# A change to a kernel

A Trainium2 kernel in raw Bass. Each change is traced through the code before it is run; then its result is given, and at the end why.

## The inputs

From the reference program:

~~~python
kernel_name = 'mk_seq_preln_d1_jaxref_r8_a2981b'
_drawn_inputs = setup_inputs
def setup_inputs(seed: int=0):
    np.random.seed(seed)
    _w = jnp.asarray
    def _L0_attn_setup():
        import jax, jax.numpy as jnp
        import numpy as np
        D_K, D_MODEL, NUM_HEADS = (64, 128, 16)
        def _xavier(key, shape):
            fan_in, fan_out = (shape[-2], shape[-1])
            limit = float(np.sqrt(6.0 / (fan_in + fan_out)))
            return jax.random.uniform(key, shape, jnp.float32, -limit, limit)
        key = jax.random.key(seed)
        kx, kq, kk, kv, ko = jax.random.split(key, 5)
        x = jax.random.normal(kx, (2, 256, D_MODEL), dtype=jnp.float32)
        w_q = _xavier(kq, (NUM_HEADS, D_MODEL, D_K))
        w_k = _xavier(kk, (NUM_HEADS, D_MODEL, D_K))
        w_v = _xavier(kv, (NUM_HEADS, D_MODEL, D_K))
        w_o = _xavier(ko, (NUM_HEADS * D_K, D_MODEL))
        return {'x': x, 'w_q': w_q, 'w_k': w_k, 'w_v': w_v, 'w_o': w_o}
    _L0_attn_in = _L0_attn_setup()
    def _L0_ffn_setup():
        import math
        import jax, jax.numpy as jnp
        import numpy as np
        B, S, D, F, E = (8, 256, 128, 512, 8)
        CAPACITY_FACTOR = 1.0
        key = jax.random.key(seed)
        k1, k2, k3, k4 = jax.random.split(key, 4)
        x = jax.random.normal(k1, (B, S, D), dtype=jnp.float32)
        Wr = jax.random.normal(k2, (D, E), dtype=jnp.float32) * (1.0 / math.sqrt(D))
        W1 = jax.random.normal(k3, (E, D, F), dtype=jnp.float32) * (1.0 / math.sqrt(D))
        W2 = jax.random.normal(k4, (E, F, D), dtype=jnp.float32) * (1.0 / math.sqrt(F))
        return {'x': x, 'Wr': Wr, 'W1': W1, 'W2': W2}
    _L0_ffn_in = _L0_ffn_setup()
    _d = {'L0_attn_x': _L0_attn_in['x'], 'L0_attn_w_q': _L0_attn_in['w_q'], 'L0_attn_w_k': _L0_attn_in['w_k'], 'L0_attn_w_v': _L0_attn_in['w_v'], 'L0_attn_w_o': _L0_attn_in['w_o'], 'L0_ffn_Wr': _L0_ffn_in['Wr'], 'L0_ffn_W1': _L0_ffn_in['W1'], 'L0_ffn_W2': _L0_ffn_in['W2']}
    _x0 = _d['L0_attn_x']
    _d['L0_attn_x'] = jax.random.normal(jax.random.fold_in(jax.random.key(seed), 1), (4, 1024, 128), dtype=_x0.dtype)
    del _x0
    return _d
def setup_inputs(seed=0):
    import zlib
    import numpy as np
    out = dict(_drawn_inputs(seed))
    spreads = {}
    factors = {}
    for name, (base, spread) in spreads.items():
        noise = np.random.default_rng([zlib.crc32(name.encode()), seed]).standard_normal(out[name].shape)
        drawn = base * np.exp(spread * noise) if base else spread * noise
        out[name] = jnp.asarray(drawn.astype(out[name].dtype))
    for name, factor in factors.items():
        out[name] = (out[name] * factor).astype(out[name].dtype)
    return out
~~~

## The kernel

This version passes the check below. Parts that the changes do not touch are left out, as marked.

~~~python
from contextlib import ExitStack
import concourse.bass as bass
from concourse import mybir
F32 = mybir.dt.float32
F32R = mybir.dt.float32r
I32 = mybir.dt.int32
U32 = mybir.dt.uint32
BF16 = mybir.dt.bfloat16
ALU = mybir.AluOpType
ACT = mybir.ActivationFunctionType
AX_X = mybir.AxisListType.X
P = 128
HALF = 512
EPS = 1e-5
OCTS = 4
def block_kernel(nc, x_in, w_q, w_k, w_v, w_o, w_r, w_1, w_2, out):
    B, S, D = x_in.shape
    H, _, DK = w_q.shape
    E, _, F = w_1.shape
    T = B * S
    TT = T // P
    QT = S // P
    KT = S // P
    HT = HALF // P
    PAIRS = B * H // 2
    HALVES = 2 * PAIRS
    HP = H // 2
    CAP = -(-T // E)
    FC = F // P
    ST = CAP // P
# ... lines 31 to 33 left out
    assert D == P and 2 * DK == P and 2 * HALF == S and CAP == HALF and PAIRS % 2 == 0 and KT == 8
# ... lines 35 to 40 left out
    W = D + 2
    slots_d = nc.dram_tensor("tokens_by_slot", (E * CAP, W), F32, kind="Internal").ap()
    out_rows = out.rearrange("b s d -> (b s) d")
    with ExitStack() as ctx:
        def sb(name, shape, dt=F32):
            return ctx.enter_context(nc.sbuf_tensor(name, shape, dt))
        def sem(name):
            return ctx.enter_context(nc.semaphore(name))
        x2 = sb("x2", [P, TT * W])[:, :].rearrange("p (t w) -> p t w", w=W)
        ring = sb("ring", [P, KT * S])
        ident = sb("ident", [P, P])
# ... lines 52 to 56 left out
        h_rows = sb("h_rows", [P, QT, D])
# ... lines 58 to 68 left out
        with ExitStack() as later:
            def sb_later(name, shape, dt=F32):
                return later.enter_context(nc.sbuf_tensor(name, shape, dt))
            w1_sb = sb_later("w1", [P, E * F])
            w2_sb = sb_later("w2", [P, FC * E * D])
            w1_high, w1_low = (sb_later(n, [P, E * F], F32R) for n in ("w1_high", "w1_low"))
            xeT_high, xeT_low = ([sb_later(f"{n}{i}", [P, HALF], F32R) for i in range(2)]
                                 for n in ("xeT_high", "xeT_low"))
            rT = [sb_later(f"rT{i}", [P, FC * HALF]) for i in range(2)]
            ye = [sb_later(f"ye{i}", [P, HALF]) for i in range(2)]
        keysA = [[sb(f"keysA{i}{p}", [P, S], F32R) for p in range(2)] for i in range(2)]
        queriesA = [[sb(f"queriesA{i}{p}", [P, S], F32R) for p in range(2)] for i in range(2)]
        keysB = [[sb(f"keysB{i}{p}", [KC, S], F32R) for p in range(2)] for i in range(2)]
        queriesB = [[sb(f"queriesB{i}{p}", [KC, S], F32R) for p in range(2)] for i in range(2)]
        hT = sb("hT", [P, 2 * S])
        h2T = hT[:, 0:S]
        wst = [sb(f"wst{i}", [P, 6 * DK]) for i in range(2)]
        wo = [sb(f"wo{i}", [P, D]) for i in range(3)]
        h_high, h_low = (sb(n, [P, S], F32R) for n in ("h_high", "h_low"))
        w_high, w_low = ([sb(f"{n}{i}", [P, 4 * DK], F32R) for i in range(2)] for n in ("w_high", "w_low"))
        qk_high, qk_rest = ([sb(f"{n}{i}", [P, HALF], F32R) for i in range(2)] for n in ("qk_high", "qk_rest"))
        V = sb("V", [P, 5 * KT * P])
        wv = sb("wv", [P, 4 * P])
        wv_high, wv_low = (sb(n, [P, 4 * P], F32R) for n in ("wv_high", "wv_low"))
        acc = [sb(f"acc{i}", [P, S]) for i in range(2)]
# ... lines 94 to 99 stand in the diff
        XE = min(E, KT * S // (ST * W))
        def xe(e):
            at = (e % XE) * ST * W
            return ring[:, at:at + ST * W].rearrange("p (n w) -> p n w", w=W)
        def P_tile(kt, p):
            at = (2 * kt + p) * HALF
            return ring[:, at:at + HALF]
        def P_both(kt):
            return ring[:, kt * S:(kt + 1) * S]
        ps_w = ctx.enter_context(nc.psum_tensor("ps_w", [P, 2 * S], F32))
        ps_m = [ctx.enter_context(nc.psum_tensor(f"ps_m{i}", [P, S], F32)) for i in range(2)]
        ps_s = [ps_w[:, i * HALF:(i + 1) * HALF] for i in range(3)]
        ps_z = ps_w[:, 3 * HALF:4 * HALF]
        lent_qk, lent_turn = ps_m[1][:, 0:HALF], ps_m[1][:, HALF:S]
        lent_out, lent_max = ps_m[0][:, 0:HALF], ps_m[0][:, HALF:S]
        x_first = sem("x_first")
        keys_filled = sem("keys_filled")
        first_cast = sem("first_cast")
        first_cast_by_dve = sem("first_cast_by_dve")
        first_copied = sem("first_copied")
        first_key_low = sem("first_key_low")
        first_low = sem("first_low")
        first_placed = [sem(f"first_placed{g}") for g in range(2)]
        x_loaded = [sem(f"x_loaded{b}") for b in range(B)]
# ... lines 124 to 133 left out
        residual_ready = sem("residual_ready")
        h_turned = sem("h_turned")
# ... lines 136 to 140 left out
        qk_done = sem("qk_done")
        qk_cast = sem("qk_cast")
        key_direct = sem("key_direct")
        qk_low = sem("qk_low")
        high_placed = [sem(f"high_placed{i}") for i in range(2)]
        low_placed = [sem(f"low_placed{i}") for i in range(2)]
        wv_loaded = sem("wv_loaded")
        wv_high_split = sem("wv_high_split")
        wv_low_split = sem("wv_low_split")
        v_done = sem("v_done")
        v_copied = sem("v_copied")
        m_done = [sem(f"m_done{p}") for p in range(2)]
        maxed = sem("maxed")
        c_turned = sem("c_turned")
        c_copied = sem("c_copied")
        c_placed = sem("c_placed")
        scores_ready = sem("scores_ready")
        exp_done = sem("exp_done")
        pv_done = sem("pv_done")
        summed = sem("summed")
        sums_done = sem("sums_done")
        sums_copied = sem("sums_copied")
        z_copied = sem("z_copied")
        recip_done = sem("recip_done")
        spread = [sem(f"spread{h}") for h in range(2)]
# ... lines 166 to 171 stand in the diff
        end_added = sem("end_added")
        end_turned = sem("end_turned")
        end_copied = sem("end_copied")
        blank_ready = sem("blank_ready")
        row_numbers = sem("row_numbers")
        slots_cleared = sem("slots_cleared")
        w1_loaded = sem("w1_loaded")
        w2_loaded = sem("w2_loaded")
        centre_ready = sem("centre_ready")
        wr_made = sem("wr_made")
        wr_ready = sem("wr_ready")
        w1_centred = sem("w1_centred")
        h2_turned = sem("h2_turned")
        h2T_ready = sem("h2T_ready")
        logits_done = sem("logits_done")
        shifted = sem("shifted")
        route_exp = sem("route_exp")
        onehot_ready = sem("onehot_ready")
        totals_ready = sem("totals_ready")
        ranks_done = sem("ranks_done")
        ranks_read = sem("ranks_read")
        index_ready = sem("index_ready")
        scattered = [sem(f"scattered{b}") for b in range(B)]
        residual_stored = sem("residual_stored")
        xe_loaded = [sem(f"xe_loaded{i}") for i in range(XE)]
# ... lines 197 to 206 left out
        def h_tok(b):
            return h_rows[:, :, :]
        def hT_of(b, g):
            at = (b % 2) * S + g * HALF
            return hT[:, at:at + HALF]
        def x_tiles(b, t0=0, nt=QT):
            return x2[:, b * QT + t0:b * QT + t0 + nt, 0:D]
        def x_tile(b, t):
            return x2[:, b * QT + t, 0:D]
        def turn_bank(b, g):
            return ps_s[g] if b == 0 else lent_turn
        def sums_bank(j, h):
            return lent_qk if (j, h) == (LAST, 0) else ps_s[2]
        end_heads = [[[lent_max, lent_turn]] * 2, [[lent_max, lent_turn], ps_s[0:2]]]
# ... lines 221 to 227 left out
        def qk_bank(j, use):
            return {(1, 0): ps_s[2], (1, 2): lent_turn}.get((j, use), lent_qk)
# ... lines 230 to 236 left out
        LAST = PAIRS - 1
# ... lines 238 to 245 left out
        def out_no(j, h):
            return 2 * j + h + 1 if j < LAST - 2 else 2 * (LAST - 2) + 2 * h + j - (LAST - 2) + 1
        def in_order(engine, pair):
            for j in range(PAIRS):
                pair(j, j % 2, j // HP)
        SPLIT_IN = {0: 0}
        SPLIT_IN.update((HP * b - 2, b) for b in range(1, B))
        def early(j, ahead):
            b, odd = divmod(j + ahead + 3, GROUP)
            return b if odd == 0 and 1 <= b < B else None
        GROUP = 4
        GROUPS = PAIRS // GROUP
        IN_LAST = {0: [(0, lent_max), (1, lent_out)], 1: [(2, lent_turn)], 2: [(3, lent_max), (4, lent_out)],
                   3: [(5, lent_turn)]}
        IN_FIRST = {0: [(6, lent_max), (7, lent_out)]}
        def single_values(j):
            return j < GROUP
        def value_tiles(j, oct):
            g, i = divmod(j, GROUP)
            if i == GROUP - 1 and g + 1 < GROUPS:
                return [(g + 1, t, bank) for t, bank in IN_LAST[oct]]
            return [(g, t, bank) for t, bank in IN_FIRST.get(oct, [])] if i == 0 and g > 0 else []
        def values_no(g, t):
            return KT * g + t + 1
        def place_of(j):
            g, i = divmod(j, GROUP)
            return 0 if g % 2 == 1 and i == GROUP - 1 else 1 + i
        def V_of(j, kt, p):
            at = (place_of(j) * KT + kt) * P + p * DK
            return V[:, at:at + DK]
        def loads_of(j):
            k = j // 2
# ... lines 278 to 283 stand in the diff
        ROUTED = [(b, 0, QT) for b in range(B - 1)] + [(B - 1, g * HT, HT) for g in range(2)]
        def part_of(u):
            b, t0, nt = ROUTED[u]
            return slice(b * QT + t0, b * QT + t0 + nt)
        def hot_of(u):
            t = part_of(u)
            return hot_b[:, t.start * E:t.stop * E]
        def steps_of(u, bank):
            nt = ROUTED[u][2]
            return [bank[:, k * QT * E:(k * QT + nt) * E].rearrange("p (t e) -> p t e", e=E) for k in range(3)]
        def known(j, *which):
            return j in which
        @block.sync
        def _(sp):
            for g in range(2):
                sp.dma_start(x_tiles(0, g * HT, HT),
                             x_t[0][:, g * HT:(g + 1) * HT, :]).then_inc(x_loaded[0] if g else x_first, 16)
            def load_tokens(b):
                sp.dma_start(x_tiles(b), x_t[b]).then_inc(x_loaded[b], 16)
            def load_weights(j, par):
                hp = j % HP
                view = wst[par][:, 0:4 * DK].rearrange("p (h t k) -> p h t k", h=2, t=2)
                if j == 0:
                    view = wst[par][:, 0:4 * DK].rearrange("p (t h k) -> p h t k", h=2, t=2)
                sp.dma_start(view[:, :, 0, :], wq_d[:, 2 * hp:2 * hp + 2, :]).then_inc(w_loaded[par], 16)
# ... lines 309 to 320 left out
            def load_wo(j):
                sp.dma_start(wo[j % 3][:, :].rearrange("p (o d) -> p o d", o=1),
                             wo_d[:, j % HP:j % HP + 1, :]).then_inc(wo_loaded[j % 3], 16)
# ... lines 324 to 356 left out
            def place(j, par, use):
                half, p = divmod(use, 2)
# ... lines 359 to 390 left out
            def pair(j, par, b):
# ... lines 392 to 416 left out
                if j >= 3:
                    sp.wait_ge(wo_done, out_no(j - 3, 1))
# ... lines 419 to 421 left out
                if j > HP and j % HP == 2:
                    store_residual(j // HP - 1)
            def store_residual(b):
                if b < B - 1:
                    sp.wait_ge(wo_added, 2 * HP * (b + 1))
                else:
                    sp.wait_ge(end_added, QT)
                sp.dma_start(out_t[b], x_tiles(b)).then_inc(residual_stored, 16)
            place_first()
            in_order(sp, pair)
# ... lines 432 to 434 left out
            for c in range(FC):
                sp.dma_start(w2_sb[:, c * E * D:(c + 1) * E * D].rearrange("p (e d) -> p e d", e=E),
# ... lines 437 to 448 left out
        def _(pool):
            pool.wait_ge(dve_consts, 2)
            pool.affine_select(out=ident[:, :], in_=ident[:, :], compare_op=ALU.is_equal, fill=0.0,
# ... lines 452 to 467 left out
            def inverse_root(n):
                v, y, t = (roots[:, n, k, :] for k in range(3))
                pool.wait_ge(moments_ready, 2 * n + 2)
                then(pool.tensor_scalar(v, moments[:, n, :, 1], EPS, None, ALU.add))
                then(pool.tensor_scalar(y.bitcast(I32), v.bitcast(I32), -0.5, float(0x5F3759DF), ALU.mult, ALU.add))
                for step in range(3):
                    then(pool.tensor_tensor(t, y, y, ALU.mult))
                    then(pool.tensor_tensor(t, t, v, ALU.mult))
                    then(pool.tensor_scalar(t, t, -0.5, 1.5, ALU.mult, ALU.add))
# ... lines 477 to 480 left out
                pool.tensor_scalar(t, t, -1.0, 0.0, ALU.mult, ALU.add).then_inc(root_ready, 1)
            def residual(b):
                pool.wait_ge(h_ready, 2 * b + 2)
                pool.tensor_tensor(x_tiles(b), x_tiles(b), h_tok(b), ALU.add).then_inc(residual_ready, 1)
# ... lines 485 to 525 left out
            def add_up(j, h, kt):
# ... lines 527 to 534 left out
                pool.tensor_tensor(acc[h][:, :], before, P_both(kt), ALU.add).then_inc(summed, 1)
            def pair(j, par, b):
                for h in range(2):
                    for kt in range(1, KT - LAST_BY_PE if known(j, LAST) and h == 1 else KT):
# ... lines 539 to 542 left out
                        if early(j, 0) is not None and (h, kt) == (0, 1):
                            inverse_root(early(j, 0))
                        if early(j, -1) is not None and (h, kt) == (0, 1):
                            residual(early(j, -1))
                        if routed(j, "b") is not None and (h, kt) == (0, 1):
                            inverse_root(B + routed(j, "b"))
                        if known(j, HP) and (h, kt) == (0, 1):
                            number_rows()
                        if routed(j, "d") is not None and h == 1 and kt % 2 == 1:
# ... lines 552 to 554 left out
                        if routed(j, "e") is not None and (h, kt) == (0, 1):
                            scatter(routed(j, "e"), range(4, QT))
                        add_up(j, h, kt)
            in_order(pool, pair)
# ... lines 559 to 561 left out
            for e in range(E):
                for n in range(ST):
                    pool.wait_ge(ye_ready, e * ST + n + 1)
                    pool.indirect_dma_start(
                        out=out_rows, in_=ye[e % 2][:, n * D:(n + 1) * D], in_offset=None,
# ... lines 567 to 569 left out
        def _(act):
            def copy_hT(b, g):
                n = 2 * b + g
                act.wait_ge(h_turned, n + 1)
# ... lines 574 to 579 left out
            def copy_h2T(b, g):
# ... lines 581 to 583 left out
                act.activation(h2T[:, g * HALF:(g + 1) * HALF], lent_turn, ACT.Copy).then_inc(h2T_ready, 1)
# ... lines 585 to 594 left out
            def first_norm(b, g):
                act.wait_ge(residual_ready, b)
                act.wait_ge(h_turned, 2 * b)
                normalise(b, b, g, lambda t: h_tok(b)[:, t, :], h_ready)
            def end_copy(h, k):
                at = (2 * h + k) * 2 * P
                act.wait_ge(end_turned, 2 * h + k + 1)
                act.activation(h2T[:, at:at + 2 * P], end_turns[k][:, 0:2 * P], ACT.Copy).then_inc(end_copied, 1)
            def copy_wr():
                act.wait_ge(wr_made, 1)
                act.activation(wr_c[:, :], lent_turn[:, 0:E], ACT.Copy).then_inc(wr_ready, 1)
# ... lines 606 to 630 left out
            def split_high_tokens(b, g):
                act.wait_ge(hT_ready, 2 * b + g + 1)
                if b > 0:
                    act.wait_ge(qk_done, 4 * HP * b - 2 + 2 * g)
# ... lines 635 to 637 left out
            def copy_v(j, par, half, bank):
                act.wait_ge(v_done, 2 * j + half + 1)
                at = place_of(j) * KT * P + half * HALF
                act.activation(V[:, at:at + HALF], bank, ACT.Copy).then_inc(v_copied, 1)
# ... lines 642 to 646 left out
            def copy_v_tile(g, t, bank):
                act.wait_ge(pv_done, OCTS * (GROUP * g - 1))
                act.wait_ge(v_done, values_no(g, t))
                at = 1 - g % 2
                act.activation(V[:, :].rearrange("p (s k c) -> p s k c", s=5, k=KT)[:, at:at + GROUP, t, :],
# ... lines 652 to 655 left out
            def copy_z(j, h):
                act.wait_ge(pv_done, 2 * (2 * j + h) + 2)
                if j >= 2:
                    act.wait_ge(wo_done, out_no(j - 2, h))
# ... lines 660 to 678 left out
            def pair(j, par, b):
                nxt = 1 - par
                last = known(j, LAST)
                for oct in range(OCTS):
# ... lines 683 to 710 left out
                    if early(j, 0) is not None and oct >= 2:
                        copy_hT(early(j, 0), oct - 2)
                    if routed(j, "c") is not None and oct < 2:
# ... lines 714 to 724 left out
                    if early(j, 0) is not None and oct < 2:
# ... lines 726 to 728 left out
                    if routed(j, "c") is not None and oct == 3:
# ... lines 730 to 744 left out
            in_order(act, pair)
# ... lines 746 to 762 left out
            ps_t = [lent_qk, lent_turn]
# ... lines 764 to 774 left out
        def _(dve):
            dve.memset(ident[:, :], 1.0).then_inc(dve_consts, 1)
# ... lines 777 to 784 left out
            def third_order(v, y, t):
                then(dve.tensor_tensor(t, y, y, ALU.mult))
                then(dve.tensor_tensor(t, t, v, ALU.mult))
                then(dve.scalar_tensor_tensor(out=t, in0=t, scalar=-10.0 / 3.0, in1=t, op0=ALU.add, op1=ALU.mult))
                then(dve.scalar_tensor_tensor(out=y, in0=t, scalar=5.0, in1=y, op0=ALU.add, op1=ALU.mult))
            def second_order(v, y, t):
# ... lines 791 to 793 left out
                return dve.scalar_tensor_tensor(out=y, in0=t, scalar=1.5 * left, in1=y, op0=ALU.add, op1=ALU.mult)
# ... lines 795 to 806 left out
            def inverse_root(n, c):
                v, y, t = (roots[:, n, k, c] for k in range(3))
                dve.wait_ge(moments_ready, 2 * n + -(-c.stop // HT))
                then(dve.tensor_scalar(v, moments[:, n, c, 1], EPS, None, ALU.add))
                then(dve.tensor_scalar(y.bitcast(I32), v.bitcast(I32), -0.5, float(0x5F3759DF), ALU.mult, ALU.add))
# ... lines 812 to 828 left out
            def second_moments(b, g):
                dve.wait_ge(wo_added, 2 * HP * (b + 1))
                find_moments(B + b, b, g)
            def choose(u, bank):
# ... lines 833 to 840 left out
                then(dve.scalar_tensor_tensor(out=marked, in0=same, scalar=-float(E), in1=iota_e[:, 0:nt, :],
                                              op0=ALU.mult, op1=ALU.add))
# ... lines 843 to 845 left out
            def add_totals(u):
                dve.wait_ge(onehot_ready, u + 1)
                with nc.allow_low_precision(reason="counts of at most eight tiles are exact"):
                    dve.tensor_reduce(totals[:, u, :], hot_of(u).rearrange("p (t e) -> p e t", e=E), AX_X,
                                      ALU.add).then_inc(totals_ready, 1)
            def find_slots(u, bank):
# ... lines 852 to 857 left out
                then(dve.tensor_reduce(rank, kept, AX_X, ALU.add))
                dve.tensor_scalar(past, rank, float(CAP), float(E * CAP), ALU.is_ge, ALU.mult)
                then(dve.scalar_tensor_tensor(out=slot, in0=first_e, scalar=float(CAP), in1=rank,
                                              op0=ALU.mult, op1=ALU.add))
                dve.scalar_tensor_tensor(out=scatter_at[:, t], in0=past, scalar=float(E * CAP), in1=slot,
                                         op0=ALU.add, op1=ALU.add).then_inc(ranks_read, 1)
            def find_shares(u):
# ... lines 865 to 867 left out
                then(dve.tensor_reduce(total, ex[:, part_of(u), :], AX_X, ALU.add))
                then(dve.reciprocal(total, total))
                dve.wait_ge(ranks_read, u + 1)
                dve.tensor_tensor(x2[:, part_of(u), D], total, roots[:, B + b, 1, t0:t0 + nt],
                                  ALU.mult).then_inc(index_ready, 1)
            def low_qk(j, use):
                s = use % 2
                if not (j == 1 and use < 2):
                    dve.wait_ge(low_placed[s], 32 * (2 * (j - 1) + use // 2))
                dve.wait_ge(qk_cast, 4 * (j - 1) + use + 1)
                dve.tensor_tensor(qk_rest[s][:, :], qk_bank(j, use), qk_high[s][:, :].bitcast(F32),
                                  ALU.subtract).then_inc(qk_low, 1)
            def cast_first(done, bank, to, c):
                dve.wait_ge(qk_done, done)
                dve.tensor_copy(to[0][1][DK:P, c], bank[DK:P, :]).then_inc(first_cast_by_dve, 1)
            def reduce_max(v, h, qt, p):
                dve.wait_ge(m_done[p], v + 1)
                dve.tensor_reduce(mxw[h][:, p * HT + qt:p * HT + qt + 1], ps_m[p][:, :], AX_X, ALU.max).then_inc(maxed, 1)
            def recip(j, h, quarter):
                c = slice(quarter * P, (quarter + 1) * P)
                dve.wait_ge(sums_copied, sums_no(j, h))
                dve.reciprocal(sums[:, c], sums[:, c]).then_inc(recip_done, 1)
            def scale_z(j, h):
                if joint(j):
                    dve.wait_ge(spread[h], 64 * (j + 1))
                else:
                    dve.wait_ge(recip_done, 4 * sums_no(j, h))
                dve.wait_ge(z_copied, 2 * j + h + 1)
                by = by_sums[h] if joint(j) else sums
                dve.tensor_tensor(z[j % 2][h][:, :], by[:, :], z[j % 2][h][:, :], ALU.mult).then_inc(z_ready, 1)
# ... lines 898 to 905 stand in the diff
                turned = end_sums[h].rearrange("p (t k c) -> p t k c", t=HT, k=2)[:, :, :, 0]
                dve.reciprocal(end_scale[:, h, :, :], turned).then_inc(end_inverse, 1)
                dve.wait_ge(end_inverse, h + 1)
                for k in range(2):
                    tiles = range(h * HT + 2 * k, h * HT + 2 * k + 2)
                    dve.wait_ge(end_out, HT if h == 0 else tiles[-1] + 1)
                    for t in tiles:
                        c = slice((t - h * HT) * P, (t - h * HT + 1) * P)
                        ins = dve.scalar_tensor_tensor(out=x_tile(b, t), in0=end_heads[h][k][0][:, c],
                                                       scalar=end_scale[:, h, t - h * HT, 0:1], in1=x_tile(b, t),
                                                       op0=ALU.mult, op1=ALU.add)
                    then(ins)
                    for t in tiles:
                        c = slice((t - h * HT) * P, (t - h * HT + 1) * P)
                        dve.scalar_tensor_tensor(out=x_tile(b, t), in0=end_heads[h][k][1][:, c],
                                                 scalar=end_scale[:, h, t - h * HT, 1:2], in1=x_tile(b, t),
                                                 op0=ALU.mult, op1=ALU.add).then_inc(end_added, 1)
                for t in range(h * HT, (h + 1) * HT):
                    dve.wait_ge(end_added, t + 1)
                    ins = dve.bn_stats(moment_parts[:, t, :], x_tile(b, t))
                then(ins)
                for t in range(h * HT, (h + 1) * HT):
                    ins = dve.bn_aggr(moments[:, n, t, :], moment_parts[:, t, :])
                then(ins)
            def end_root(h):
                n, c = 2 * B - 1, slice(h * HT, (h + 1) * HT)
                v, y, t = (roots[:, n, k, c] for k in range(3))
                then(dve.tensor_scalar(v, moments[:, n, c, 1], EPS, None, ALU.add))
                then(dve.tensor_scalar(y.bitcast(I32), v.bitcast(I32), -0.5, float(0x5F3759DF), ALU.mult, ALU.add))
# ... lines 935 to 942 left out
                dve.wait_ge(root_ready, B + b if b < B - 1 else B + u)
                e = ex[:, t, :]
                dve.tensor_tensor(e, e, wide(roots[:, B + b, 1, t0:t0 + nt], nt), ALU.mult).then_inc(shifted, 1)
            def pair(j, par, b):
                nxt = 1 - par
                first, last = known(j, 0), known(j, LAST)
                for oct in range(OCTS):
                    v = 8 * j + 6 + 2 * oct
                    h, qt = (1, 2) if oct == 0 else (0, 2 * oct - 2) if oct < 3 else (1, 0)
                    if not (last and oct >= 2):
                        vh, vqt = ((1, 1), (1, 3), (0, 1), (0, 3))[oct]
                        reduce_max(v - 1, vh, vqt, 1)
                        reduce_max(v - 1, vh, vqt, 0)
                    if oct == 2 and last:
                        scale_z(j - 1, 1)
                    if oct == 1 and not first:
                        recip(j - 1, 1, 0)
                    if oct == 3 and known(j, LAST - 1):
                        recip(j, 0, 0)
                    if last and oct == 3:
                        end_half(0)
                    if first and oct == 0:
                        low_qk(1, 1)
                    if oct < 2 and not last:
# ... lines 967 to 972 stand in the diff
                        recip(j - 1, 1, 1)
                    if oct == 3 and known(j, LAST - 1):
                        recip(j, 0, 1)
                    if routed(j, "c") is not None and oct == 2:
                        choose(routed(j, "c"), lent_turn)
                        shift(routed(j, "c"))
                    if routed(j, "d") is not None and oct == 0:
                        find_slots(routed(j, "d"), lent_turn)
                        find_shares(routed(j, "d"))
                    both = routed(j, "c") is not None or known(j, LAST - 1)
                    if j >= 2 and not last:
                        if oct == 0 or oct == 2 and not both:
                            scale_z(j - 2, oct // 2)
                        if oct == 0 and both:
                            scale_z(j - 2, 1)
                    if last and oct == 0:
                        scale_z(j - 2, 1)
                        scale_z(j - 1, 0)
                    if oct == 2 and not (first or last or both):
                        recip(j - 1, 1, 3)
                    if not (last and oct >= 1):
                        if oct in (1, 3) and not (first and oct == 1):
                            dve.wait_ge(c_turned, 2 * j + (1 if oct == 1 else 2))
                        reduce_max(v, h, qt, 1)
# ... lines 997 to 1006 left out
                    if early(j, 1) is not None and oct in (0, 2):
                        first_moments(early(j, 1), oct // 2)
                    if routed(j, "a") is not None and oct in (0, 2):
                        second_moments(routed(j, "a"), oct // 2)
                    if routed(j, "c") is not None and oct == 2:
                        add_totals(routed(j, "c"))
                    if known(j, 2) and oct == 1:
                        dve.tensor_scalar(centre[:, :], ident[:, :], -1.0 / D, None, ALU.add).then_inc(centre_ready, 1)
# ... lines 1015 to 1023 left out
            in_order(dve, pair)
# ... lines 1025 to 1038 left out
            ps_t = [lent_qk, lent_turn]
            def finish(e, tiles):
                if e >= 2:
                    dve.wait_ge(stored[e % 2], 16 * ST * (e // 2))
                for n in tiles:
                    dve.wait_ge(down_done, e * ST + n + 1)
                    dve.scalar_tensor_tensor(out=ye[e % 2][:, n * D:(n + 1) * D], in0=down_bank(n),
                                             scalar=xe(e)[:, n, D:D + 1], in1=xe(e)[:, n, 0:D],
                                             op0=ALU.mult, op1=ALU.add).then_inc(ye_ready, 1)
# ... lines 1048 to 1069 left out
        def _(pe):
            pe.wait_ge(consts, 3)
            pe.wait_ge(dve_consts, 4)
            def spin(times, bank=ps_z):
                for _ in range(times):
                    pe.matmul(bank[:, 0:P], ident[:, :], ident[:, :], start=True, stop=True)
            def turn_h(b, g):
                pe.wait_ge(h_ready, 2 * b + g + 1)
                for i in range(HT):
                    mm = pe.transpose(turn_bank(b, g)[:, i * P:(i + 1) * P], h_tok(b)[:, HT * g + i, :], ident[:, :])
                mm.then_inc(h_turned, 1)
            def project_qk(j, par, use, b):
                half, p = divmod(use, 2)
                w, c = slice(p * P, (p + 1) * P), slice(half * HALF, (half + 1) * HALF)
                bank = qk_bank(j, use)
                if known(j, 1):
                    pe.wait_ge(w_loaded[par], 48)
                    mm = pe.matmul(bank, wst[par][:, w], hT[:, c], start=True, stop=True)
                else:
# ... lines 1089 to 1092 left out
                    mm = pe.matmul(bank, w_high[par][:, w], h_high[:, c], start=False, stop=True)
                mm.then_inc(qk_done, 1)
            def project_v(j, par, half, b, bank):
                pe.wait_ge(w_loaded[par], loads_of(j))
                for i in range(HT):
                    t = b * S + half * HALF + i * P
                    mm = pe.matmul(bank[:, i * P:(i + 1) * P], hT[:, t:t + P],
                                   wst[par][:, 4 * DK:6 * DK], start=True, stop=True)
                mm.then_inc(v_done, 1)
            def project_tile(g, t, bank):
                b, c = GROUP * g // HP, slice(t * P, (t + 1) * P)
# ... lines 1104 to 1111 left out
            def max_scores(v, par, h, qt):
                at = h * HALF + qt * P
                pe.wait_ge(maxed, 2 * v)
                for kh in range(2):
                    for p in (1, 0):
                        r = slice(p * DK, (p + 1) * DK)
                        mm = pe.matmul(ps_m[p][:, kh * HALF:(kh + 1) * HALF], queriesA[par][p][r, at:at + P],
                                       keysA[par][p][r, kh * HALF:(kh + 1) * HALF], start=True, stop=True)
                        if kh == 1:
                            mm.then_inc(m_done[p], 1)
            def first_visit(v, p):
                at, r = v * P, slice(p * DK, (p + 1) * DK)
                if v > 0:
                    pe.wait_ge(maxed, 2 * v - p)
                for kh in range(2):
                    mm = pe.matmul(ps_m[p][:, kh * HALF:(kh + 1) * HALF], queriesA[0][p][r, at:at + P],
                                   keysA[0][p][r, kh * HALF:(kh + 1) * HALF], start=True, stop=True)
                mm.then_inc(m_done[p], 1)
# ... lines 1130 to 1144 left out
            def turn_max(j, h, bank):
                pe.wait_ge(maxed, 8 * (2 * j + h) + 8)
                pe.transpose(bank[0:2 * HT, 0:P], mxw[h][:, :], ident[:, :]).then_inc(c_turned, 1)
# ... lines 1148 to 1165 left out
            def values(j, par, oct):
# ... lines 1167 to 1173 left out
                for i in range(4):
                    kt = 4 * (oct % 2) + i
                    pe.wait_ge(exp_done, 2 * UNITS * j + 8 * oct + 2 * i + 2)
                    for p in range(2):
                        mm = pe.matmul(ps_z[p * DK:(p + 1) * DK, :],
                                       V_of(j, kt, p), P_tile(kt, p),
                                       start=(kt == 0), stop=(kt == KT - 1))
                mm.then_inc(pv_done, 1)
            def sums_by_pe(j, h, tiles):
                for kt in tiles:
                    for p in range(2):
                        pe.matmul(sums_bank(j, h)[p * DK:(p + 1) * DK, :], ones[:, :], P_tile(kt, p),
                                  start=(kt == KT - LAST_BY_PE), stop=False)
            def softmax_sums(j, h, by_pe=0):
                bank = sums_bank(j, h)
                pe.wait_ge(summed, 7 * (2 * j + h) + 7 - by_pe)
                if joint(j):
                    for p in range(2):
                        for half in range(2):
                            at = p * DK + half * DK // 2
                            mm = pe.matmul(bank[at:at + DK // 2, :], ones[:, 0:DK // 2],
                                           acc[half][:, p * HALF:(p + 1) * HALF], start=True, stop=True)
                    mm.then_inc(sums_done, 1)
                    return
                for p in range(2):
                    mm = pe.matmul(bank[p * DK:(p + 1) * DK, :], ones[:, :], acc[h][:, p * HALF:(p + 1) * HALF],
                                   start=(by_pe == 0), stop=True)
                mm.then_inc(sums_done, 1)
            def project_out(j, h, bank):
                pe.wait_ge(wo_loaded[j % 3], 16 * (j // 3) + 16)
# ... lines 1204 to 1213 stand in the diff
                for i in range(HT):
                    mm = pe.transpose(lent_turn[:, i * P:(i + 1) * P], x_tile(b, HT * g + i), ident[:, :])
                mm.then_inc(h2_turned, 1)
            def make_logits(u, bank, tiles):
                b, t0, nt = ROUTED[u]
                pe.wait_ge(wr_ready, 1)
                if b < B - 1:
                    pe.wait_ge(h2T_ready, 2 * b + 2)
                else:
                    if u == B:
                        pe.wait_ge(ranks_read, B)
                    pe.wait_ge(end_copied, (t0 + tiles[-1]) // 2 + 1)
                for t in tiles:
                    mm = pe.matmul(bank[:, t * E:(t + 1) * E], h2T[:, (t0 + t) * P:(t0 + t + 1) * P], wr_c[:, :],
                                   start=True, stop=True)
                if tiles[-1] == nt - 1:
                    mm.then_inc(logits_done, 1)
            def end_turn_sums(h):
                pe.wait_ge(sums_copied, sums_no(LAST, h))
                if h == 1:
                    pe.wait_ge(z_copied, HALVES)
                for i in range(HT):
                    mm = pe.transpose(end_sums[h][:, i * P:(i + 1) * P], sums[:, i * P:(i + 1) * P], ident[:, :])
                mm.then_inc(sums_turned, 1)
            def end_project(h, tiles):
                pe.wait_ge(wo_loaded[LAST % 3], 16 * (LAST // 3) + 16)
                pe.wait_ge(z_copied, 2 * LAST + h + 1)
                for i in tiles:
                    for p in range(2):
                        r = slice(p * DK, (p + 1) * DK)
                        mm = pe.matmul(end_heads[h][i // 2][p][:, i * P:(i + 1) * P], z[LAST % 2][h][r, i * P:(i + 1) * P], wo[LAST % 3][r, :],
                                       start=True, stop=True)
                    mm.then_inc(end_out, 1)
            def end_turn(h, k):
# ... lines 1248 to 1250 left out
                for i in range(2):
                    mm = pe.transpose(end_turns[k][:, i * P:(i + 1) * P],
                                      x_tile(B - 1, h * HT + 2 * k + i), ident[:, :])
                mm.then_inc(end_turned, 1)
            def count_ranks(u, bank):
# ... lines 1256 to 1261 left out
                for t in range(nt - 1):
                    one = hot_of(u)[:, t * E:(t + 1) * E].rearrange("p (o e) -> p o e", o=1)
                    mm = pe.matmul(made[:, t + 1:nt, :], ones_b[:, :], one.to_broadcast([P, nt - 1 - t, E]),
                                   start=False, stop=(u == 0 and t == nt - 2), skip_group_check=True)
                for w in range(u):
                    mm = pe.matmul(made, ones_b[:, :], totals[:, w:w + 1, :].to_broadcast([P, nt, E]),
                                   start=False, stop=(w == u - 1), skip_group_check=True)
                mm.then_inc(ranks_done, 1)
            def pair(j, par, b):
                nxt = 1 - par
                first, last = known(j, 0), known(j, LAST)
                next_b, second_b = (j + 1) // HP, (j + 2) // HP
                for oct in range(OCTS):
                    all_out = 16 * j + 12 + 4 * oct
                    turn = (early(j, 0), oct - 2) if early(j, 0) is not None and oct >= 2 else None
# ... lines 1277 to 1281 left out
                            pe.wait_ge(sums_copied, sums_no(j, 0))
                        scores(j, par, oct, k)
                    if not last and oct < 2:
                        pe.wait_ge(maxed, all_out - 1)
                        project_qk(j + 1, nxt, 1 if first and oct == 0 else 2 + oct, next_b)
                    if oct >= 2 and not known(j, LAST - 1, LAST):
                        pe.wait_ge(maxed, all_out - 1)
                        project_qk(j + 2, par, oct - 2, second_b)
                    if last and oct == 3:
                        end_turn_sums(0)
                        end_project(0, range(HT))
                    if c is not None and oct == 2:
                        pe.wait_ge(maxed, all_out - 1)
                        make_logits(c, lent_turn, range(0, HT))
                    scores(j, par, oct, 3)
                    tiles = value_tiles(j, oct)
                    for made in tiles:
                        if made[2] is lent_max:
                            pe.wait_ge(maxed, all_out)
                            project_tile(*made)
                    scores(j, par, oct, 4)
                    if not (last and oct >= 2):
                        pe.wait_ge(maxed, all_out)
                    if oct in (0, 2) and single_values(j + 1):
                        project_v(j + 1, nxt, oct // 2, next_b, lent_out)
# ... lines 1307 to 1312 stand in the diff
                        project_qk(1, 1, 2, 0)
                    if turn is not None:
                        turn_h(*turn)
                    if c is not None and oct < 2:
                        turn_h2(c, oct)
                    if known(j, B) and oct == 0:
                        pe.wait_ge(wr_loaded, 16)
                        pe.wait_ge(centre_ready, 1)
                        pe.matmul(lent_turn[:, 0:E], centre[:, :], wr[:, :], start=True, stop=True).then_inc(wr_made, 1)
                    if c is not None and oct == 2:
                        make_logits(c, lent_turn, range(HT, QT))
                    if routed(j, "d") is not None and oct == 0:
                        count_ranks(routed(j, "d"), lent_turn)
                    if oct == 1:
                        turn_max(j, 1, lent_max)
                    if not last and oct == 3:
                        turn_max(j + 1, 0, lent_max)
                    for k in range(5, 8):
                        scores(j, par, oct, k)
                    v = 8 * j + 6 + 2 * oct
                    visits = not (last and oct >= 1)
                    if visits:
                        if not last and oct < 2:
                            pe.wait_ge(qk_low, 4 * j + 3 + oct)
                        if oct >= 2 and not known(j, LAST - 1, LAST):
                            pe.wait_ge(qk_low, 4 * (j + 1) + oct - 1)
                        if oct in (0, 2) and single_values(j + 1):
                            pe.wait_ge(v_copied, 2 * (j + 1) + oct // 2 + 1)
                        for g, t, _ in tiles:
                            pe.wait_ge(v_copied, values_no(g, t))
                        if outputs(j, oct) is not None:
# ... lines 1344 to 1349 stand in the diff
                            pe.wait_ge(wr_ready, 1)
                        if c is not None and oct == 2:
                            pe.wait_ge(onehot_ready, c + 1)
                        if routed(j, "d") is not None and oct == 0:
                            pe.wait_ge(ranks_read, routed(j, "d") + 1)
                        if oct in (1, 3):
                            pe.wait_ge(c_copied, 2 * j + 2 + oct // 2)
                        if oct == 1:
                            highs_placed(j + 1)
                        if oct == 3:
                            later_highs_placed(j + 1)
                    def visit(v, second):
                        if oct == 0:
                            max_scores(v, par, 1, 2 + second)
                        elif oct < 3:
                            max_scores(v, nxt, 0, 2 * oct - 2 + second)
                        else:
                            max_scores(v, nxt, 1, second)
                    if visits:
                        visit(v, 0)
                    if last and oct == 3:
                        end_turn(0, 0)
                        end_turn(0, 1)
                    values(j, par, oct)
                    if oct == 0 and not first:
# ... lines 1375 to 1416 left out
            in_order(pe, pair)
            pe.wait_ge(wo_added, 2 * LAST)
# ... lines 1419 to 1439 left out
            ps_t = [lent_qk, lent_turn]
            def turn_tokens(e):
# ... lines 1442 to 1444 left out
                for i in range(ST):
                    mm = pe.transpose(ps_t[e % 2][:, i * P:(i + 1) * P], xe(e)[:, i, 0:D], ident[:, :])
                mm.then_inc(xe_turned, 1)
            def down(e):
                for st in range(ST):
# ... lines 1450 to 1452 left out
                    for c in range(FC):
                        if st == 0:
                            pe.wait_ge(relu_done[c % 2], FC // 2 * e + c // 2 + 1)
                        mm = pe.matmul(down_bank(st),
                                       rT[e % 2][:, c * HALF + st * P:c * HALF + (st + 1) * P],
                                       w2_sb[:, (c * E + e) * D:(c * E + e + 1) * D], start=(c == 0), stop=(c == FC - 1))
                    mm.then_inc(down_done, 1)
# ... lines 1460 to 1502 left out
~~~

## The check

Each version is built for the chip and then run in the instruction-level simulator with its race detector on. The run must end, and the outputs must be finite and agree with the reference within bounds. A version can fail by a data race, a semaphore race, a deadlock, NaN or inf, wrong values, a read of memory that it has not written, or a refusal by the build. The simulator fills memory that was never written with NaN and refuses most reads of bytes that still belong to an earlier tile.

## Change 1, to the kernel above

~~~diff
--- before.py
+++ after.py
@@ -94,6 +94,7 @@
         z = [[sb(f"z{i}{h}", [P, HALF]) for h in range(2)] for i in range(2)]
         by_sums = [sb(f"by_sums{h}", [P, HALF]) for h in range(2)]
         sums = sb("sums", [P, HALF])
+        outT = h_rows[:, :, :].rearrange("p t d -> p (t d)")
         mxw = [sb(f"mxw{i}", [P, 2 * HT]) for i in range(2)]
         mxt = [sb(f"mxt{i}", [2 * HT, P], F32R) for i in range(2)]
         ones = sb("ones", [P, DK])
@@ -166,6 +167,8 @@
         z_ready = sem("z_ready")
         wo_done = sem("wo_done")
         wo_added = sem("wo_added")
+        back_turned = sem("back_turned")
+        back_added = sem("back_added")
         sums_turned = sem("sums_turned")
         end_inverse = sem("end_inverse")
         end_out = sem("end_out")
@@ -278,6 +281,11 @@
             return 48 * min(k + 1, GROUP // 2) + 32 * max(k + 1 - GROUP // 2, 0)
         ROUTE_FROM = PAIRS - 10
         assert all(ROUTE_FROM + 2 * b >= HP * (b + 1) + 1 for b in range(1, B - 1)) and ROUTE_FROM + 2 * B + 2 <= PAIRS
+        def transposed(j):
+            return 0 < j // HP < B - 1 and j % HP < HP - 1
+        def back(j, oct):
+            b, pair = divmod(j - HP - 1, HP)
+            return (b, oct - 2) if pair == 0 and 0 < b < B - 1 and oct >= 2 else None
         def routed(j, role):
             b, odd = divmod(j - ROUTE_FROM - "abcd-e".index(role), 2)
             return b if odd == 0 and 0 <= b < B - 1 else None
@@ -898,8 +906,28 @@
             def add_out(j, h, bank):
                 b = j // HP
                 dve.wait_ge(wo_done, out_no(j, h))
+                if transposed(j):
+                    at = outT[:, h * HALF:(h + 1) * HALF]
+                    if j % HP > 0:
+                        dve.wait_ge(wo_added, out_no(j, h) - 2)
+                        dve.tensor_tensor(at, bank, at, ALU.add).then_inc(wo_added, 1)
+                    else:
+                        if b == 1:
+                            dve.wait_ge(residual_ready, B)
+                            dve.wait_ge(h_turned, 2 * B)
+                        else:
+                            dve.wait_ge(back_turned, 2 * b - 2)
+                        dve.tensor_copy(at, bank).then_inc(wo_added, 1)
+                    return
+                if 0 < b < B - 1:
+                    dve.wait_ge(back_added, 2 * b + h - 1)
                 at = x_tiles(b, h * HT, HT)
                 dve.tensor_tensor(at, bank.rearrange("p (t d) -> p t d", d=D), at, ALU.add).then_inc(wo_added, 1)
+            def add_back(b, g):
+                dve.wait_ge(back_turned, 2 * b + g - 1)
+                dve.wait_ge(residual_ready, b + 1)
+                at = x_tiles(b, g * HT, HT)
+                dve.tensor_tensor(at, lent_turn.rearrange("p (t d) -> p t d", d=D), at, ALU.add).then_inc(back_added, 1)
             def end_half(h):
                 n, b = 2 * B - 1, B - 1
                 dve.wait_ge(sums_turned, h + 1)
@@ -967,6 +995,8 @@
                         low_qk(j + 1, 2 + oct)
                     if oct >= 2 and not known(j, LAST - 1, LAST):
                         low_qk(j + 2, oct - 2)
+                    if back(j, oct) is not None:
+                        add_back(*back(j, oct))
                     if outputs(j, oct) is not None:
                         add_out(*outputs(j, oct), lent_out)
                     if oct == 1 and not first:
@@ -1204,10 +1234,19 @@
                 pe.wait_ge(z_ready, 2 * j + h + 1)
                 if known(j, LAST - 2, LAST - 1) and (j, h) != (LAST - 2, 0):
                     pe.wait_ge(wo_added, out_no(j, h) - 1)
+                if transposed(j):
+                    pe.matmul(bank, wo[j % 3][:, :], z[j % 2][h][:, :], start=True, stop=True).then_inc(wo_done, 1)
+                    return
                 for i in range(HT):
                     mm = pe.matmul(bank[:, i * P:(i + 1) * P], z[j % 2][h][:, i * P:(i + 1) * P], wo[j % 3][:, :],
                                    start=True, stop=True)
                 mm.then_inc(wo_done, 1)
+            def turn_back(b, g):
+                pe.wait_ge(wo_added, 2 * HP * (b + 1) - 2)
+                for i in range(g * HT, (g + 1) * HT):
+                    mm = pe.transpose(lent_turn[:, (i - g * HT) * P:(i - g * HT + 1) * P],
+                                      outT[:, i * P:(i + 1) * P], ident[:, :])
+                mm.then_inc(back_turned, 1)
             def turn_h2(b, g):
                 pe.wait_ge(wo_added, 2 * HP * (b + 1))
                 pe.wait_ge(residual_ready, b + 1)
@@ -1307,6 +1346,8 @@
                     for made in tiles:
                         if made[2] is not lent_max:
                             project_tile(*made)
+                    if back(j, oct) is not None:
+                        turn_back(*back(j, oct))
                     if outputs(j, oct) is not None:
                         project_out(*outputs(j, oct), lent_out)
                     if first and oct == 0:
@@ -1344,6 +1385,9 @@
                             pe.wait_ge(wo_added, out_no(*outputs(j, oct)))
                         if turn is not None:
                             pe.wait_ge(hT_ready, 2 * turn[0] + turn[1] + 1)
+                        if back(j, oct) is not None:
+                            b, g = back(j, oct)
+                            pe.wait_ge(back_added, 2 * b + g - 1)
                         if c is not None and oct < 2:
                             pe.wait_ge(h2T_ready, 2 * c + oct + 1)
                         if known(j, B) and oct == 0:
~~~

### Trace

1. The diff, in order.
 - `outT` is a view of `h_rows`, [P, 1024] fp32. It takes no new space.
 - Semaphores `back_turned` and `back_added` are added.
 - `transposed(j)` and `back(j, oct)` are added.
 - `add_out` gains a transposed branch into `outT`, and a wait on `back_added` for the untransposed pairs of blocks 1 and 2.
 - `add_back` reads `lent_turn` and adds into `x_tiles`.
 - The DVE pair loop calls `add_back` just before `add_out`.
 - `project_out` gains one matmul with `wo` stationary and `z` moving.
 - `turn_back` transposes `outT` into `lent_turn`.
 - The PE loop calls `turn_back` before `project_out`, and waits on `back_added` before the visit.

2. Constants: B=4, S=1024, H=16, so PAIRS=32, HP=8, QT=8, HT=4, LAST=31, GROUP=4, ROUTE_FROM=22. `transposed(j)` holds for j=8..14 and 16..22. For `back`, `divmod(j-9, 8)` gives (1,0) at j=17 and (2,0) at j=25, with oct 2 giving g=0 and oct 3 giving g=1. Pairs 15 and 23 stay untransposed and carry the new `back_added` wait.

3. Operands. In the transposed matmul, `wo` [128 k, 128 d] is stationary and `z` [128 k, 512 q] moves, so the bank holds [d, q], 512 fp32. The Trainium skill's PSUM page limits one output to one 2 KiB bank, which is exactly filled. `turn_back` takes fp32 blocks of `outT` against `ident`, giving [q, d], which matches the layout of `x_tiles`. Tile i = g*HT + i agrees with `turn_h`. The shapes are legal and the values are right.

4. Is `h_rows` free when `outT` is first written? At j=8 the copy waits `residual_ready` ≥ 4 and `h_turned` ≥ 8. `early` puts `turn_h(3, ·)` at j=9 octs 2 and 3. `early(j, -1)` puts `residual(3)` at j=10, on Pool at (h, kt)=(0,1). `scale_z(8, 0)` falls in pair 10, so its output comes after `turn_h(3, 1)` and can wait for a Pool operation placed at the start of pair 10. For block 2, j=16 waits `back_turned` ≥ 2, met by pair 17's transposes. The reads of `h_rows` are finished before the overwrite.

5. Is `lent_turn` free at pairs 17 and 25? `IN_LAST` uses it only where j%4 = 3, and both pairs are 1 mod 4. `routed(j, "c")` is 24, 26, 28. `routed(j, "d")` is 25, 27, 29, using it at oct 0 and closed by `ranks_read` before the visit. `turn_back` follows `pe.wait_ge(maxed, all_out)`, and the visit waits `back_added` 2b+g-1: 1, 2, 3, 4. No bank overlap appears.

6. Who writes `back_added`, and where do its waiters stand? The only increment is in `add_back`, on DVE. For b=1 it occurs in pair 17 at oct 2 (to 1) and oct 3 (to 2). The waiter is `dve.wait_ge(back_added, 2 * b + h - 1)` in `add_out`, also on DVE: (15,0) needs 1 and (15,1) needs 2. Since both are one in-order stream, `add_out(15, 0)` must be issued in oct 2 of pair 17 or later.

7. Where is `add_out(15, 0)` issued? The body of `outputs` is left out, so its place is bounded by printed lines.
 - Lower bound: `project_out` waits `z_ready` 2j+h+1, and `scale_z(j - 2, oct // 2)` runs in pair j at oct 0 for h=0 and oct 2 for h=1. It stands after the `add_out` call of that oct. So h=0 is projected from oct 1 and h=1 from oct 3.
 - Upper bound: `second_moments(2, 0)` runs on DVE in pair 26 at oct 0 and waits `wo_added` ≥ 48, which is `out_no(23, 1)`. The passing kernel therefore adds (23,1) by then, and with the lower bound that means pair 25 oct 3 or pair 26 oct 0.

8. Can outputs use octs 0 and 2? They go to `lent_out`. `project_v(j + 1, nxt, oct // 2, next_b, lent_out)` fills that bank at octs 0 and 2 in the early pairs. `IN_LAST` fills it at octs 0 and 2 for j%4 = 3 below pair 31, for example pair 15. The waits on `v_copied` that release it come only later, before the visit, while `project_out` sits between and has no such wait. An output in those octs would overwrite values not yet copied. Generic outputs therefore stand in octs 1 and 3, with (j-2,0) at oct 1 and (j-2,1) at oct 3. A special case for a pair such as 17, where `lent_out` is idle in oct 2, cannot be excluded from the printed lines, though nothing printed calls for one.

9. Pair 17 by hand under that schedule.
 - Oct 1: PE issues `project_out(15, 0)`, raising `wo_done` to 31, then waits `wo_added` ≥ 31 (`out_no`) before its visit.
 - DVE reaches `add_out(15, 0)`: `wo_done` ≥ 31 holds, and `transposed(15)` is false because 15%8 = 7. Since 0 < 1 < 3, it waits `back_added` ≥ 1, and the value is 0.
 - The increment to 1 is `add_back(1, 0)`, later on the same DVE stream at oct 2.
 - That operation needs `back_turned` ≥ 1 from `turn_back(1, 0)`, which PE issues at oct 2, while PE is still held at `wo_added` ≥ 31.
 DVE and PE hold each other, and no other engine increments either semaphore. This closes a cycle on every schedule.

10. Could the wait be met from an earlier pair? `back` at j=9 gives b=0, which the condition 0 < b rejects, so `back_added` is still 0 at pair 17. The suspicion stands.

11. Remaining places. `turn_back` waits `wo_added` ≥ 30, which is `out_no(14, 1)`, the last transposed addition, added in pair 16. That is correct. Within the transposed branch, `wo_added` ≥ `out_no - 2` orders the read of `at` after the previous pair's write. `store_residual(1)` waits `wo_added` ≥ 32, which follows both back additions through the `add_out` waits. No race appears there.

12. Weighing. Values, banks and lifetimes hold. The decisive fault is the place of `back` in octs 2 and 3, against the first untransposed output, which the printed lines place in oct 1. The forecast is a hang at pair 17. The doubt left is the unprinted body of `outputs`.

Verdict before the run: it deadlocks (chance of passing: 13 in 100).

### Result

The version deadlocked.

~~~text
DeadlockException: Deadlock detected!
simulate(): machine quiescent with 7 timeline(s) still parked — deadlock:
  Core 0: DVE waits for an instruction of its own.
  Core 0: DVE is stuck at I-9155 (TensorTensor, kernel.py:925): back_added (Sem166) is 0 and must be >= 1. DVE I-9174 (TensorTensor, kernel.py:930) would add 1, but comes 11 instructions after this wait, on the same engine; 3 more instructions would add to it.
  Core 0: PL is stuck at I-2724 (EventSemaphore, just before kernel.py:543): exp_done (Sem153) is 560 and must be >= 564. ACT I-6034 (Activation, kernel.py:686) would add 1, but comes 3 instructions after I-6029, where ACT is stuck; 463 more instructions would add to it.
  Core 0: PE is stuck at I-15146 (EventSemaphore, just before kernel.py:1148): wo_added (Sem164) is 30 and must be >= 31. DVE I-9155 (TensorTensor, kernel.py:925) would add 1, but DVE is stuck at it; 31 more instructions would add to it.
  Core 0: SP is stuck at I-1042 (EventSemaphore, just before kernel.py:397): recip_done (Sem159) is 65 and must be >= 68. DVE I-9157 (Reciprocal, kernel.py:897) would add 1, but comes 1 instruction after I-9155, where DVE is stuck; 62 more instructions would add to it.
  Core 0: ACT is stuck at I-6029 (EventSemaphore, just before kernel.py:668): pv_done (Sem154) is 69 and must be >= 70. PE I-15165 (Matmult, kernel.py:1208) would add 1, but comes 15 instructions after I-15146, where PE is stuck; 58 more instructions would add to it.
~~~

## Trying a fix

Step 9 found this: `add_out(15, 0)` is I-9155, `back_added` is 0 against 1, and PE is held at `wo_added` 30 against 31. The half-0 addition must precede `add_back`, so their order is reversed there; half 1 keeps its wait. Block 2 has the same slip.

~~~diff
--- before.py
+++ after.py
@@ -920,10 +920,11 @@
                         dve.tensor_copy(at, bank).then_inc(wo_added, 1)
                     return
-                if 0 < b < B - 1:
-                    dve.wait_ge(back_added, 2 * b + h - 1)
+                if h == 1 and 0 < b < B - 1:
+                    dve.wait_ge(back_added, 2 * b)
                 at = x_tiles(b, h * HT, HT)
                 dve.tensor_tensor(at, bank.rearrange("p (t d) -> p t d", d=D), at, ALU.add).then_inc(wo_added, 1)
             def add_back(b, g):
                 dve.wait_ge(back_turned, 2 * b + g - 1)
+                dve.wait_ge(wo_added, 2 * HP * (b + 1) - 1)
                 dve.wait_ge(residual_ready, b + 1)
                 at = x_tiles(b, g * HT, HT)
~~~

`add_out(15, 0)` now runs without `back_added`, and `add_back(1, 0)` waits for its count 31; block 2 waits for 47. The last addition still waits for both back additions, so counts 32 and 48 still release complete rows to the store and the moments. The risk is that an unprinted case of `outputs` places (23, 0) after oct 1 of pair 25, or that a later fault was hidden. Both look unlikely. Chance of passing: 86 in 100.

The patched version passed the check.

The run confirms that no deadlock or race remains in the simulator; the patched version was not run on a chip. The patch cures the fault and keeps all of the change. The new wait is superfluous for g=1, which touches other tiles. "must precede" holds only while `back` stays in octs 2 and 3: `back` in octs 1 and 2 would be another place to mend. Naming block 2 and the order in pair 25 guessed at the left-out body of `outputs`. The pass bears both out: in the patched version DVE waits at `add_back(2, 0)` for `wo_added` 47, which only its own `add_out(23, 0)` supplies, so that addition is issued first.

## Why change 1 failed

The rule is that an in-order engine cannot meet a wait by an instruction it issues later. The printed code puts `add_back` in octs 2 and 3 and leaves the place of the addition to the left-out body of `outputs`; the message shows that the addition comes first, with the increment 11 instructions after it. The Trainium skill calls DVE's queue strict FIFO. Before the change `add_out` had no wait on its own engine's later work. A chip would hang too: the skill lists unsatisfiable semaphore waits as a cause of hangs (not run).

The trace in hindsight. The forecast was right, and its cause is the real one. Steps 6 and 9 decided it.

Step 7 is false where it says `scale_z` runs "at oct 0 for h=0 and oct 2 for h=1" of pair j without exception: in pairs 24, 26, 28 and 30 `both` is true and `scale_z(j - 2, 1)` runs at oct 0, and in pair 31 the `last` branch runs it at oct 0 too. Pair 17 is not among them, so the finding stands.

Steps 7 and 8 inferred oct 1 because the body of `outputs` is left out. The result settles that doubt for pair 17, since DVE stopped at the addition before any `add_back`. The trace named no second fault, and the patched version's pass shows none.

To carry over. When a change makes an engine wait on a semaphore that only the same engine increments, lay out that engine's instruction order by pair and oct and check that before each wait the engine has issued as many increments as the wait needs.
